# A change to a kernel

A Trainium2 kernel in Tile for eight cores. Each change is traced through the code before it is run; then its result is given, and at the end why.

## The inputs

From the reference program:

~~~python
kernel_name = 'mk_sandwich_d1_jaxref_r4_2019e7'
~~~

The reference program's inputs, by name, type and shape, before any split over the cores:

~~~text
L0_attn_x: bfloat16 [4, 1024, 512]
L0_attn_w_qkv: bfloat16 [1536, 512]
L0_attn_b_qkv: bfloat16 [1536]
L0_attn_w_out: bfloat16 [512, 512]
L0_attn_b_out: bfloat16 [512]
L0_ffn_router_weight: bfloat16 [8, 512]
L0_ffn_gate_up_proj: bfloat16 [8, 704, 512]
L0_ffn_down_proj: bfloat16 [8, 512, 352]
L0_ffn_sh_gate_w: bfloat16 [1408, 512]
L0_ffn_sh_up_w: bfloat16 [1408, 512]
L0_ffn_sh_down_w: bfloat16 [512, 1408]
L0_ffn_shared_gate_w: bfloat16 [1, 512]
~~~

## The kernel

This version passes the check below.

~~~python
import math
import ml_dtypes
import numpy as np
from concourse import bass, mybir
from concourse.libnrt import PhysicalAddress, get_dma_mask_from_physical, logical_to_physical_core_id
ALL = ("core_a", "core_b", "hbm")
BF = mybir.dt.bfloat16
HF = mybir.dt.float16
F32 = mybir.dt.float32
U32 = mybir.dt.uint32
I32 = mybir.dt.int32
ACT = mybir.ActivationFunctionType
ALU = mybir.AluOpType
AX = mybir.AxisListType
RG = [list(range(8))]
EPS = 1e-5
NT = 15
ROW = 514
FAR = 1 << 20
def input_shard_spec():
    return {
        "L0_attn_x": (("core_a", "core_b"), "hbm", None),
        "L0_ffn_gate_up_proj": (ALL, None, None),
        "L0_ffn_down_proj": (ALL, None, None),
        "L0_ffn_sh_gate_w": (ALL, None),
        "L0_ffn_sh_up_w": (ALL, None),
        "L0_ffn_sh_down_w": (ALL, None),
    }
def _consts():
    n_h = 16
    start = 2.0 ** (-(2.0 ** (-(math.log2(n_h) - 3))))
    slope = np.array([start ** (i + 1) for i in range(n_h)], dtype=np.float64)
    lam = np.exp(-slope)
    pos = np.arange(128, dtype=np.float64)
    diff = pos[None, :] - pos[:, None]
    mask = np.zeros((128, 4, 4, 128))
    qdec = np.zeros((128, 4, 128))
    lamn = np.zeros((128, 4, 4, 32))
    kdec = np.zeros((128, 16))
    for g in range(4):
        for j in range(4):
            h = 4 * g + j
            mask[:, j, g, :] = np.where(diff >= 0, lam[h] ** np.maximum(diff, 0), 0.0)
            qdec[32 * j : 32 * j + 32, g, :] = lam[h] ** (pos + 1.0)
            kdec[:, h] = lam[h] ** (127.0 - pos)
            for n in range(4):
                lamn[32 * j : 32 * j + 32, n, g, :] = lam[h] ** (128.0 * n)
    hf = np.float16
    ident_h = np.eye(128).astype(hf)
    upper = (pos[:, None] < pos[None, :]).astype(hf)
    ones_h = np.ones((128, 128), hf)
    hfc = np.concatenate(
        [ident_h, qdec.reshape(128, 512).astype(hf), upper, ones_h, mask.reshape(128, 2048).astype(hf)], axis=1
    )
    bfc = np.eye(128).astype(ml_dtypes.bfloat16)
    odd = np.zeros((128, 8))
    odd[:, 1::2] = 1.0
    iota8 = np.tile(np.arange(8.0), (128, 1))
    e = np.arange(8)
    tri = np.tile(((e[None, :] < e[:, None]) * 128.0).reshape(1, 64), (128, 1))
    thr = np.tile(np.arange(4) * 128.0, (128, 1))
    jv = np.tile(np.arange(16.0) * 128.0, (128, 1))
    fc = np.concatenate([lamn.reshape(128, 512), kdec, odd, iota8, tri, thr, jv], axis=1).astype(np.float32)
    pair = (np.arange(2)[None, :, None] * 512 + np.arange(4)[None, None, :] * 128 + np.arange(128)[:, None, None])
    pair = pair.reshape(128, 8).astype(np.uint32)
    init = np.zeros((128, ROW // 2), np.uint32)
    init[:, ROW // 2 - 1] = FAR
    return hfc, bfc, fc, pair, init
def kernel(tc, ins, outs):
    nc = tc.nc
    PE = mybir.EngineType.PE
    out = outs[0]
    x = ins["L0_attn_x"]
    hfc_np, bfc_np, fc_np, pair_np, init_np = _consts()
    hfc_d = nc.inline_tensor(hfc_np, name="hfc")
    bfc_d = nc.inline_tensor(bfc_np, name="bfc")
    fc_d = nc.inline_tensor(fc_np, name="fc")
    pair_d = nc.inline_tensor(pair_np, name="pairc")
    init_d = nc.inline_tensor(init_np, name="initc")
    hS = nc.dram_tensor("hS", [NT * 128, ROW], HF)
    yD = nc.dram_tensor("yD", [1024, 512], BF)
    with (
        tc.sbuf_pool(name="per", bufs=1) as per,
        tc.sbuf_pool(name="wk", bufs=2) as wk,
        tc.psum_pool(name="ps", bufs=4) as ps,
    ):
        att_cm = tc.sbuf_pool(name="att", bufs=1)
        att = att_cm.__enter__()
        pid = nc.vector.partition_id()
        def psum(shape, dt, name):
            return ps.tile(shape, dt, tag="ps", name=name)
        def psum2(shape, dt, name):
            return ps.tile(shape, dt, tag="sc", name=name)
        order = tc.manual_schedule()
        order.__enter__()
        xs = per.tile([128, 4, 512], BF, name="xs")
        xv = x[:, :, :].rearrange("a (t p) h -> p (a t) h", p=128)
        nc.sync.dma_start(out=xs[:, 0:1], in_=xv[:, 0:1])
        nc.scalar.dma_start(out=xs[:, 1:2], in_=xv[:, 1:2])
        nc.sync.dma_start(out=xs[:, 2:4], in_=xv[:, 2:4])
        hfc = per.tile([128, 2944], HF, name="hfc_s")
        nc.sync.dma_start(out=hfc[:, 0:128], in_=hfc_d[:, 0:128])
        b12 = att.tile([12, 128], BF, name="b12")
        nc.scalar.dma_start(out=b12[:], in_=ins["L0_attn_b_qkv"][:].rearrange("(a b) -> a b", a=12))
        bfc = per.tile([128, 128], BF, name="bfc_s")
        nc.scalar.dma_start(out=bfc[:], in_=bfc_d[:, :])
        wqkv = per.tile([128, 4, 1536], BF, tag="wqkv", name="wqkv")
        for part in (1, 2, 0):
            sl = slice(part * 512, part * 512 + 512)
            nc.sync.dma_start_transpose(out=wqkv[:, :, sl], in_=ins["L0_attn_w_qkv"][sl, :])
        vbias = att.tile([128, 512], BF, name="vbias")
        nc.sync.dma_start(out=vbias[:], in_=ins["L0_attn_b_qkv"][1024:1536].unsqueeze(0).broadcast_to([128, 512]))
        fc = per.tile([128, 512 + 16 + 8 + 8 + 64 + 4 + 16], F32, name="fc_s")
        nc.sync.dma_start(out=fc[:], in_=fc_d[:, :])
        m_gu = att.tile([128, 4, 2, 176], BF, name="m_gu")
        nc.sync.dma_start_transpose(out=m_gu[:, :, 0, :], in_=ins["L0_ffn_sh_gate_w"][:, :])
        nc.sync.dma_start_transpose(out=m_gu[:, :, 1, :], in_=ins["L0_ffn_sh_up_w"][:, :])
        m_egu = att.tile([128, 4, 704], BF, name="m_egu")
        nc.sync.dma_start_transpose(out=m_egu[:], in_=ins["L0_ffn_gate_up_proj"][0, :, :])
        m_sd = per.tile([128, 11, 64], BF, name="m_sd")
        nc.sync.dma_start_transpose(out=m_sd[:], in_=ins["L0_ffn_sh_down_w"][:, :])
        wout = att.tile([128, 4, 512], BF, name="wout")
        nc.sync.dma_start_transpose(out=wout[:], in_=ins["L0_attn_w_out"][:, :])
        nc.sync.dma_start(out=hfc[:, 128:2944], in_=hfc_d[:, 128:2944])
        ednat = att.tile([128, 4, 352], BF, name="ednat")
        nc.sync.dma_start(
            out=ednat[:], in_=ins["L0_ffn_down_proj"][0, :, :].rearrange("(a p) i -> p a i", p=128)
        )
        rwn = att.tile([9, 512], BF, name="rwn")
        nc.sync.dma_start(out=rwn[0:8, :], in_=ins["L0_ffn_router_weight"][:, :])
        nc.sync.dma_start(out=rwn[8:9, :], in_=ins["L0_ffn_shared_gate_w"][:, :])
        obias = att.tile([1, 512], BF, name="obias")
        nc.sync.dma_start(out=obias[:], in_=ins["L0_attn_b_out"][:].rearrange("(a b) -> a b", a=1))
        pairt = per.tile([128, 8], U32, name="pairt")
        nc.sync.dma_start(out=pairt[:], in_=pair_d[:, :])
        initt = att.tile([128, ROW // 2], U32, name="initt")
        nc.sync.dma_start(out=initt[:], in_=init_d[:, :])
        ident = hfc[:, 0:128]
        qdec = hfc[:, 128:640].rearrange("p (g c) -> p g c", g=4)
        upper = hfc[:, 640:768]
        ones_h = hfc[:, 768:896]
        mask = hfc[:, 896:2944].rearrange("p (a b) -> p a b", a=4)
        lamn = fc[:, 0:512]
        kdec = fc[:, 512:528]
        oddt = fc[:, 528:536]
        iota8 = fc[:, 536:544]
        tri = fc[:, 544:608].rearrange("p (a b) -> p a b", a=8)
        thr = fc[:, 608:612]
        jv = fc[:, 612:628]
        neghalf = per.tile([128, 4], F32, name="neghalf")
        nc.gpsimd.memset(neghalf[:], -0.5)
        ones = per.tile([1, 128], BF, name="ones")
        nc.gpsimd.memset(ones[:], 1.0)
        bd = att.tile([128, 4, 4, 128], HF, name="bd")
        nc.gpsimd.memset(bd[:], 0.0)
        sloc = att.tile([128, 5, 128], F32, name="sloc")
        nc.gpsimd.memset(sloc[:, 0, :], 0.0)
        nc.scalar.activation(sloc[:, 4, 0:1], sloc[:, 0, 0:1], ACT.Silu)
        warm = psum([128, 512], F32, "warm")
        for _ in range(10):
            nc.tensor.matmul(warm[:], bd[:, 0, 0, :], bd[:, 0].rearrange("p g f -> p (g f)"), start=True, stop=True)
        a_gu = per.tile([128, 8, 8, 176], BF, name="a_gu")
        a_egu = per.tile([128, 8, 4, 704], BF, name="a_egu")
        a_ed = per.tile([128, 8, 3, 512], BF, name="a_ed")
        a_st = per.tile([128, 8, 128], HF, name="a_st")
        m_ed = att.tile([128, 3, 512], BF, name="m_ed")
        m_st = per.tile([128, 128], HF, name="m_st")
        def rstd_of(var, rstd, k):
            ve = wk.tile([128, k], F32, tag=f"ve{k}", name="ve")
            nc.vector.tensor_scalar_add(ve[:], var, EPS)
            nc.gpsimd.tensor_tensor(out=rstd, in0=ve[:], in1=neghalf[:, 0:k], op=ALU.pow)
        def stats(src, mv):
            st = wk.tile([128, 6], F32, tag="st", name="st", bufs=4)
            nc.vector.bn_stats(out=st[:], in_=src)
            nc.vector.bn_aggr(out=mv, in_=st[:])
        u = per.tile([128, 4, 512], F32, name="u")
        sh2 = per.tile([128, 4], F32, name="sh2")
        hT = per.tile([128, 4, 512], HF, name="hT")
        rw_s = per.tile([128, 4, 16], BF, name="rw_s")
        sig = per.tile([128, 4], F32, name="sig")
        w12 = per.tile([128, 2, 4], F32, name="w12")
        posu = per.tile([128, 2, 4], U32, name="posu")
        ej = per.tile([1, 16], I32, name="ej")
        if True:
            zk = att.tile([128, 2 * 4 * ROW], HF, tag="zk", name="zk")
            zT = zk[:, 0:2048].rearrange("p (a b) -> p a b", a=4)
            kd = zk[:, 2048:4096].rearrange("p (a b) -> p a b", a=4)
            mv1 = att.tile([128, 4, 2], F32, name="mv1")
            rs1 = att.tile([128, 4], F32, name="rs1")
            zs = []
            def znorm(t):
                z = wk.tile([128, 512], HF, tag="z", name="z", bufs=4)
                nc.vector.tensor_scalar(
                    out=z[:], in0=xs[:, t, :], scalar1=mv1[:, t, 0:1], scalar2=rs1[:, t : t + 1],
                    op0=ALU.subtract, op1=ALU.mult,
                )
                zs.append(z)
            stats(xs[:, 0, :], mv1[:, 0, :])
            stats(xs[:, 1, :], mv1[:, 1, :])
            rstd_of(mv1[:, 0:2, 1], rs1[:, 0:2], 2)
            stats(xs[:, 2, :], mv1[:, 2, :])
            stats(xs[:, 3, :], mv1[:, 3, :])
            rstd_of(mv1[:, 2:4, 1], rs1[:, 2:4], 2)
            for t in range(4):
                znorm(t)
            cc_cm = tc.collective(
                replica_groups=RG,
                shared_outs=[a_gu[:], a_egu[:], a_ed[:], a_st[:], m_gu[:], m_egu[:], m_sd[:]],
                sems=4,
            )
            cc = cc_cm.__enter__()
            sems = cc.sems
            def bcast(k, dst, src, pattern, cc=cc, sems=sems):
                inc = cc.remote_dma_broadcast_einops(dst, src, remote_sem=sems[k], repeat=pattern)
                cc.wait_inc(sems[k], inc, acquire=[dst])
            bt = psum2([128, 12], BF, "bt")
            nc.tensor.transpose(bt[:], b12[:], bfc[0:12, 0:12])
            bcol = att.tile([128, 12], F32, name="bcol")
            nc.scalar.copy(bcol[:], bt[:])
            for t in range(4):
                tp = psum([128, 4, 128], HF, "tp")
                for hc in range(4):
                    nc.tensor.transpose(tp[:, hc, :], zs[t][:, hc * 128 : hc * 128 + 128], ident)
                if t < 3:
                    nc.scalar.copy(zT[:, :, t * 128 : t * 128 + 128], tp[:])
                else:
                    nc.vector.tensor_copy(zT[:, :, t * 128 : t * 128 + 128], tp[:])
            qT = att.tile([128, 4, 512], HF, name="qT")
            qdT = att.tile([128, 4, 512], HF, name="qdT")
            kT = att.tile([128, 4, 512], HF, name="kT")
            vv = att.tile([128, 4, 512], HF, name="vv")
            for g in range(4):
                pk = psum2([128, 512], F32, "pk")
                for hc in range(4):
                    nc.tensor.matmul(
                        pk[:], wqkv[:, hc, 512 + g * 128 : 640 + g * 128], zT[:, hc, :], start=hc == 0, stop=hc == 3
                    )
                nc.scalar.activation(kT[:, g, :], pk[:], ACT.Identity, bias=bcol[:, 4 + g : 5 + g])
            def vproj(t):
                pv = psum([128, 512], F32, "pv")
                for hc in range(4):
                    nc.tensor.matmul(
                        pv[:], zT[:, hc, t * 128 : t * 128 + 128], wqkv[:, hc, 1024:1536], start=hc == 0, stop=hc == 3
                    )
                nc.vector.tensor_tensor(out=vv[:, t, :], in0=pv[:], in1=vbias[:], op=ALU.add)
            def kdecay(n):
                tk = psum2([128, 16, 32], HF, "tk")
                for g in range(4):
                    nc.tensor.transpose(
                        tk[:, 4 * g : 4 * g + 4, :].rearrange("p a b -> p (a b)"), kT[:, g, n * 128 : n * 128 + 128], ident
                    )
                nc.vector.tensor_tensor(
                    out=kd[:, n, :].rearrange("p (h d) -> p h d", h=16),
                    in0=tk[:],
                    in1=kdec.unsqueeze(2).broadcast_to([128, 16, 32]),
                    op=ALU.mult,
                )
            def qproj(g, half):
                ts = slice(half * 256, half * 256 + 256)
                pq = psum([128, 256], F32, "pq")
                for hc in range(4):
                    nc.tensor.matmul(
                        pq[:], wqkv[:, hc, g * 128 : g * 128 + 128], zT[:, hc, ts], start=hc == 0, stop=hc == 3
                    )
                nc.scalar.activation(qT[:, g, ts], pq[:], ACT.Identity, bias=bcol[:, g : g + 1])
            def qdecay(half):
                ts = slice(half * 256, half * 256 + 256)
                for g in range(4):
                    nc.vector.tensor_tensor(
                        out=qdT[:, g, ts].rearrange("p (n c) -> p n c", n=2),
                        in0=qT[:, g, ts].rearrange("p (n c) -> p n c", n=2),
                        in1=qdec[:, g : g + 1, :].broadcast_to([128, 2, 128]),
                        op=ALU.mult,
                    )
            vproj(0)
            for t in range(1, 4):
                kdecay(t - 1)
                vproj(t)
            kdecay(3)
            qproj(0, 0)
            qproj(1, 0)
            up = psum2([128, 4, 4, 32], F32, "up")
            for n in range(4):
                for h in range(16):
                    hs = slice(h * 32, h * 32 + 32)
                    j = h % 4
                    nc.tensor.matmul(
                        up[32 * j : 32 * j + 32, n, h // 4, :], kd[:, n, hs], vv[:, n, hs], start=True, stop=True
                    )
            qproj(2, 0)
            qproj(3, 0)
            nc.vector.tensor_copy(sloc[:, 1, :], up[:, 0].rearrange("p g d -> p (g d)"))
            for n in range(1, 4):
                tmp = wk.tile([128, 128], F32, tag="stmp", name="stmp")
                nc.vector.tensor_mul(tmp[:], sloc[:, n, :], lamn[:, 128:256])
                nc.vector.tensor_add(sloc[:, n + 1, :], tmp[:], up[:, n].rearrange("p g d -> p (g d)"))
            nc.vector.tensor_copy(m_st[:], sloc[:, 4, :])
            bcast(1, a_st[:], m_st[:], "R p f -> S p R f")
            bcast(0, a_gu[:], m_gu[:].rearrange("p a b k -> p (a b) k"), "R p a k -> S p a R k")
            par = att.tile([128, 1], F32, name="par")
            nc.vector.tensor_copy(par[:], oddt[:, bass.ds(pid, 1)])
            mvo = att.tile([128, 4, 2], F32, name="mvo")
            r2 = att.tile([128, 4], F32, name="r2")
            mvu = att.tile([128, 4, 2], F32, name="mvu")
            r3 = att.tile([128, 4], F32, name="r3")
            sTms, oaccs, aTs, pos_ = {}, {}, {}, {}
            def scores(n):
                cs = slice(n * 128, n * 128 + 128)
                sTm = sTms[n] = att.tile([128, 4, 512], HF, tag="sTm", name="sTm", bufs=2)
                sc = [psum2([128, 4, 128], F32, f"sc{j}") for j in range(4)]
                for j in range(4):
                    rw = slice(32 * j, 32 * j + 32)
                    for g in range(4):
                        nc.tensor.matmul(sc[j][:, g, :], kT[rw, g, cs], qT[rw, g, cs], start=True, stop=True)
                for j in range(4):
                    src = sc[j][:].rearrange("p g c -> p (g c)")
                    if j:
                        raw = att.tile([128, 512], HF, tag="raw", name="raw", bufs=2)
                        nc.scalar.copy(raw[:], src)
                        nc.vector.tensor_tensor(out=sTm[:, j, :], in0=raw[:], in1=mask[:, j, :], op=ALU.mult)
                    else:
                        nc.vector.tensor_tensor(out=sTm[:, j, :], in0=src, in1=mask[:, j, :], op=ALU.mult)
            def intra(n):
                oacc = oaccs[n] = psum([128, 4, 128], F32, "oacc")
                for j in (0, 1, 2, 3):
                    for g in range(4):
                        h = 4 * g + j
                        nc.tensor.matmul(
                            oacc[32 * j : 32 * j + 32, g, :],
                            vv[:, n, h * 32 : h * 32 + 32],
                            sTms[n][:, j, g * 128 : g * 128 + 128],
                            start=g == 0, stop=False, skip_group_check=True,
                        )
            def states():
                carry = att.tile([128, 4, 128], F32, name="carry")
                nc.vector.scalar_tensor_tensor(
                    out=carry[:],
                    in0=a_st[:, bass.ds(pid & 6, 1), :].broadcast_to([128, 4, 128]),
                    scalar=par[:],
                    in1=lamn.rearrange("p (n f) -> p n f", n=4),
                    op0=ALU.mult, op1=ALU.mult,
                )
                tot = att.tile([128, 4, 128], HF, name="tot")
                nc.vector.tensor_add(tot[:], carry[:], sloc[:, 0:4])
                for j in range(4):
                    rw = slice(32 * j, 32 * j + 32)
                    dst = bd[rw].rearrange("p n g f -> p (n g) f")[:, :, 32 * j : 32 * j + 32]
                    src = tot[rw].rearrange("p n (g d) -> p (n g) d", g=4)
                    if j < 3:
                        nc.vector.tensor_copy(dst, src)
                    else:
                        nc.scalar.copy(dst, src)
            def inter(n):
                cs = slice(n * 128, n * 128 + 128)
                for g in range(4):
                    nc.tensor.matmul(
                        oaccs[n][:, g, :], bd[:, n, g, :], qdT[:, g, cs], start=False, stop=g == 3, skip_group_check=True
                    )
                aT = aTs[n] = att.tile([128, 4, 128], HF, tag="aT", name="aT", bufs=2)
                nc.scalar.copy(aT[:], oaccs[n][:])
            def proj(t):
                po = pos_[t] = psum([128, 512], F32, "po")
                nc.tensor.matmul(po[:], ones[:], obias[:], start=True, stop=False)
                for g in range(4):
                    nc.tensor.matmul(po[:], aTs[t][:, g, :], wout[:, g, :], start=False, stop=g == 3)
                stats(po[:], mvo[:, t, :])
                rstd_of(mvo[:, t, 1:2], r2[:, t : t + 1], 1)
            def resid(t):
                nc.vector.scalar_tensor_tensor(
                    out=u[:, t, :], in0=pos_[t][:], scalar=r2[:, t : t + 1], in1=xs[:, t, :], op0=ALU.mult, op1=ALU.add
                )
                stats(u[:, t, :], mvu[:, t, :])
                rstd_of(mvu[:, t, 1:2], r3[:, t : t + 1], 1)
            nms = {}
            def norm(t):
                nm = wk.tile([128, 1], F32, tag="nm", name="nm")
                nc.vector.scalar_tensor_tensor(
                    out=nm[:], in0=mvu[:, t, 0:1], scalar=-1.0, in1=r3[:, t : t + 1], op0=ALU.mult, op1=ALU.mult
                )
                nc.scalar.activation(
                    hrow[:, 0, t, 0:512], u[:, t, :], ACT.Identity, bias=nm[:], scale=r3[:, t : t + 1]
                )
                nc.vector.scalar_tensor_tensor(
                    out=sh2[:, t : t + 1], in0=mvo[:, t, 0:1], scalar=-1.0, in1=r2[:, t : t + 1],
                    op0=ALU.mult, op1=ALU.mult,
                )
                nc.gpsimd.tensor_copy(hrow[:, 1, t, 0:512], hrow[:, 0, t, 0:512])
            def htrans(t):
                tp2 = psum([128, 4, 128], HF, "tp2")
                for hc in range(4):
                    nc.tensor.transpose(tp2[:, hc, :], hrow[:, 0, t, hc * 128 : hc * 128 + 128], ident)
                nc.scalar.copy(hT[:, :, t * 128 : t * 128 + 128], tp2[:])
            gv = a_gu[:].rearrange("p a r k -> p a (r k)")
            acts = []
            def shared_gu(half, lo, hi):
                if not acts:
                    acts.append(per.tile([128, 11, 512], BF, tag="wqkv", name="act"))
                act = acts[0]
                ts = slice(half * 256, half * 256 + 256)
                for b in range(lo, hi):
                    bs = slice(b * 128, b * 128 + 128)
                    pg = psum2([128, 256], F32, "pg")
                    pu = psum2([128, 256], F32, "pu")
                    for hc in range(4):
                        nc.tensor.matmul(pg[:], gv[:, 2 * hc, bs], hT[:, hc, ts], start=hc == 0, stop=hc == 3)
                    for hc in range(4):
                        nc.tensor.matmul(pu[:], gv[:, 2 * hc + 1, bs], hT[:, hc, ts], start=hc == 0, stop=hc == 3)
                    sg = wk.tile([128, 256], BF, tag="sg", name="sg", bufs=2)
                    nc.scalar.activation(sg[:], pg[:], ACT.Silu)
                    nc.vector.tensor_mul(act[:, b, ts], pu[:], sg[:])
            def own_down():
                for b, lo in enumerate((0, 128, 224)):
                    td = psum([128, 4, 128], BF, "td")
                    for a in range(4):
                        nc.tensor.transpose(td[:, a, :], ednat[:, a, lo : lo + 128], bfc[:])
                    nc.scalar.copy(m_ed[:, b, :], td[:].rearrange("p a b -> p (a b)"))
                nc.gpsimd.memset(m_ed[0:32, 2, :], 0.0)
                rT = psum([128, 4, 16], BF, "rT")
                for hc in range(4):
                    nc.tensor.transpose(rT[:, hc, 0:9], rwn[:, hc * 128 : hc * 128 + 128], bfc[0:9, 0:9])
                nc.scalar.copy(rw_s[:, :, 0:9], rT[:, :, 0:9])
            hrow_t = att.tile([128, 2 * 4 * ROW], HF, tag="zk", name="hrow")
            hrow = hrow_t[:].rearrange("p (k t r) -> p k t r", k=2, t=4)
            nc.gpsimd.tensor_copy(
                hrow.rearrange("p k t r -> p (k t) r")[:, :, 512:514].bitcast(U32), pairt[:].unsqueeze(2)
            )
            scores(0)
            qproj(0, 1)
            qproj(1, 1)
            qdecay(0)
            qproj(2, 1)
            scores(1)
            qproj(3, 1)
            intra(0)
            states()
            inter(0)
            intra(1)
            qdecay(1)
            scores(2)
            inter(1)
            proj(0)
            nc.scalar.dma_start(
                out=hS[:, :].rearrange("(j p) r -> p j r", p=128),
                in_=initt[:].bitcast(HF).unsqueeze(1).broadcast_to([128, NT, ROW]),
            )
            scores(3)
            resid(0)
            intra(2)
            proj(1)
            inter(2)
            bcast(2, a_egu[:], m_egu[:], "R p a k -> S p R a k")
            norm(0)
            intra(3)
            resid(1)
            proj(2)
            inter(3)
            htrans(0)
            norm(1)
            resid(2)
            proj(3)
            htrans(1)
            norm(2)
            resid(3)
            shared_gu(0, 0, 2)
            htrans(2)
            norm(3)
            shared_gu(0, 2, 4)
            htrans(3)
            own_down()
            bcast(3, a_ed[:], m_ed[:], "R p a k -> S p R a k")
            lg = psum([128, 4, 16], F32, "lg")
            for t in range(4):
                for hc in range(4):
                    nc.tensor.matmul(
                        lg[:, t, 0:9], hT[:, hc, t * 128 : t * 128 + 128], rw_s[:, hc, 0:9], start=hc == 0, stop=hc == 3
                    )
            ls = att.tile([128, 4, 16], F32, name="ls")
            nc.vector.tensor_copy(ls[:, :, 0:9], lg[:, :, 0:9])
            mx = att.tile([128, 4, 8], F32, name="mx")
            mi = att.tile([128, 4, 8], U32, name="mi")
            for t in range(4):
                nc.vector.max(out=mx[:, t, :], in_=ls[:, t, 0:8])
                nc.vector.max_index(out=mi[:, t, :], in_max=mx[:, t, :], in_values=ls[:, t, 0:8])
            mif = att.tile([128, 2, 4], F32, name="mif")
            nc.vector.tensor_copy(mif[:], mi[:, :, 0:2].rearrange("p t k -> p k t"))
            oh = att.tile([128, 2, 4, 8], F32, name="oh")
            nc.vector.tensor_tensor(
                out=oh[:].rearrange("p k t e -> p (k t) e"),
                in0=iota8.unsqueeze(1).broadcast_to([128, 8, 8]),
                in1=mif[:].rearrange("p k t -> p (k t)").unsqueeze(2).broadcast_to([128, 8, 8]),
                op=ALU.is_equal,
            )
            ms = att.tile([128, 4, 8], HF, name="ms")
            nc.vector.tensor_add(ms[:], oh[:, 0], oh[:, 1])
            shared_gu(0, 4, 6)
            rk = psum([128, 8, 8], F32, "rk")
            rkv = rk[:].rearrange("p a b -> p (a b)")
            msv = ms[:].rearrange("p a b -> p (a b)")
            tt = psum([128, 8], F32, "tt")
            for t in range(4):
                nc.tensor.matmul(tt[:], ones_h, ms[:, t, :], start=t == 0, stop=t == 3)
            nc.tensor.matmul(rkv[:, 0:32], upper, msv, start=True, stop=False, skip_group_check=True)
            for s in range(1, 4):
                nc.tensor.matmul(
                    rkv[:, 8 * s : 32], ones_h, msv[:, 0 : 32 - 8 * s], start=False, stop=s == 3, skip_group_check=True
                )
            cmp_ = att.tile([128, 8, 4], F32, name="cmp_")
            nc.vector.tensor_tensor(
                out=cmp_[:], in0=tt[:].unsqueeze(2).broadcast_to([128, 8, 4]),
                in1=thr.unsqueeze(1).broadcast_to([128, 8, 4]), op=ALU.is_gt,
            )
            ntl = att.tile([128, 8], F32, name="ntl")
            nc.vector.tensor_reduce(out=ntl[:], in_=cmp_[:], axis=AX.X, op=ALU.add)
            cs_ = att.tile([128, 8, 8], F32, name="cs_")
            nc.vector.tensor_tensor(out=cs_[:], in0=tri, in1=ntl[:].unsqueeze(1).broadcast_to([128, 8, 8]), op=ALU.mult)
            base = att.tile([128, 8], F32, name="base")
            nc.vector.tensor_reduce(out=base[:], in_=cs_[:], axis=AX.X, op=ALU.add)
            slot = att.tile([128, 4, 8], F32, name="slot")
            nc.vector.tensor_tensor(
                out=slot[:], in0=rk[:, 0:4, :], in1=base[:].unsqueeze(1).broadcast_to([128, 4, 8]), op=ALU.add
            )
            prod = att.tile([128, 2, 4, 8], F32, name="prod")
            nc.vector.tensor_tensor(
                out=prod[:].rearrange("p k t e -> p k (t e)"),
                in0=oh[:].rearrange("p k t e -> p k (t e)"),
                in1=slot[:].rearrange("p t e -> p (t e)").unsqueeze(1).broadcast_to([128, 2, 32]),
                op=ALU.mult,
            )
            posf = att.tile([128, 8], F32, name="posf")
            nc.vector.tensor_reduce(
                out=posf[:], in_=prod[:].rearrange("p k t e -> p (k t) e"), axis=AX.X, op=ALU.add
            )
            nc.vector.tensor_copy(posu[:].rearrange("p k t -> p (k t)"), posf[:])
            order.__exit__(None, None, None)
            scat = []
            for t in range(4):
                for k in range(2):
                    i = nc.gpsimd.indirect_dma_start(
                        out=hS[:, :],
                        out_offset=bass.IndirectOffsetOnAxis(ap=posu[:, k, t : t + 1], axis=0),
                        in_=hrow[:, k, t, :],
                        in_offset=None,
                    )
                    for p in scat:
                        tc.declare_no_dep(i.ins, p.ins, reason="slots are unique")
                    scat.append(i)
            shared_gu(0, 6, 11)
            ende = att.tile([1, 8], F32, name="ende")
            nc.vector.scalar_tensor_tensor(
                out=ende[:], in0=ntl[0:1], scalar=128.0, in1=base[0:1], op0=ALU.mult, op1=ALU.add
            )
            ecmp = att.tile([1, 16, 8], F32, name="ecmp")
            nc.vector.tensor_tensor(
                out=ecmp[:], in0=ende[:].unsqueeze(1).broadcast_to([1, 16, 8]),
                in1=jv[0:1].unsqueeze(2).broadcast_to([1, 16, 8]), op=ALU.is_le,
            )
            ejf = att.tile([1, 16], F32, name="ejf")
            nc.vector.tensor_reduce(out=ejf[:], in_=ecmp[:], axis=AX.X, op=ALU.add)
            nc.vector.tensor_scalar_min(ej[:], ejf[:], 7.0)
            dm = att.tile([128, 4], F32, name="dm")
            nc.vector.tensor_sub(dm[:], mx[:, :, 0], mx[:, :, 1])
            th = att.tile([128, 8], F32, name="th")
            nc.scalar.activation(th[:, 0:4], dm[:], ACT.Tanh, scale=0.5)
            nc.scalar.activation(th[:, 4:8], ls[:, :, 8], ACT.Tanh, scale=0.5)
            nc.vector.tensor_scalar(out=w12[:, 0], in0=th[:, 0:4], scalar1=0.5, scalar2=0.5, op0=ALU.mult, op1=ALU.add)
            nc.vector.tensor_scalar(out=w12[:, 1], in0=th[:, 0:4], scalar1=-0.5, scalar2=0.5, op0=ALU.mult, op1=ALU.add)
            nc.vector.tensor_scalar(out=sig[:], in0=th[:, 4:8], scalar1=0.5, scalar2=0.5, op0=ALU.mult, op1=ALU.add)
            shared_gu(1, 0, 11)
        cc_cm.__exit__(None, None, None)
        att_cm.__exit__(None, None, None)
        ffn_cm = tc.sbuf_pool(name="ffn", bufs=1, reuse_waits="tile")
        ffn = ffn_cm.__enter__()
        a_sd = ffn.tile([128, 11, 8, 64], BF, name="a_sd")
        if True:
            act = acts[0]
            dg = ffn.tile([128, 2, 4, 128], HF, name="dg")
            for k in range(2):
                for t in range(4):
                    nc.vector.tensor_scalar_mul(dg[:, k, t, :], ident, w12[:, k, t : t + 1])
            XT = ffn.tile([128, 4, NT * 128], HF, name="XT")
            ids = ffn.tile([128, NT, 2], HF, name="ids")
            tick = ffn.tile([1, 4], HF, name="tick")
            for q, (lo, hi) in enumerate(((0, 256), (256, 640), (640, 1280), (1280, 1920))):
                nc.sync.dma_start_transpose(out=XT[:, :, lo:hi], in_=hS[lo:hi, 0:512])
                nc.vector.tensor_copy(tick[:, q : q + 1], XT[0:1, 0, lo : lo + 1])
                if q == 0:
                    nc.scalar.dma_start(out=ids[:], in_=hS[:, 512:514].rearrange("(j p) r -> p j r", p=128))
            _, evals = nc.values_load_multi_w_load_instructions(
                ej[0:1, 0:NT], engines=[PE], min_val=0, max_val=7,
                skip_runtime_bounds_check_because="ej counts experts and is clamped to 7",
            )
            ats = {}
            def gate_up(j):
                e = evals[j]
                eg = psum2([128, 352], F32, "eg")
                eu = psum2([128, 352], F32, "eu")
                for hc in range(4):
                    nc.tensor.matmul(
                        eg[:], XT[:, hc, j * 128 : j * 128 + 128], a_egu[:, bass.ds(e, 1), hc, 0:352], start=hc == 0, stop=hc == 3
                    )
                for hc in range(4):
                    nc.tensor.matmul(
                        eu[:], XT[:, hc, j * 128 : j * 128 + 128], a_egu[:, bass.ds(e, 1), hc, 352:704], start=hc == 0, stop=hc == 3
                    )
                es = ffn.tile([128, 352], BF, tag="es", name="es", bufs=3)
                nc.scalar.activation(es[:], eg[:], ACT.Silu)
                at = ats[j] = ffn.tile([128, 352], BF, tag="at", name="at", bufs=3)
                nc.vector.tensor_mul(at[:], eu[:], es[:])
            yscat, aT2s = [], {}
            def atrans(j):
                ap_ = psum([128, 3, 128], BF, "ap_")
                for b, lo in enumerate((0, 128, 224)):
                    nc.tensor.transpose(ap_[:, b, :], ats[j][:, lo : lo + 128], bfc[:])
                aT2 = aT2s[j] = ffn.tile([128, 3, 128], BF, tag="aT2", name="aT2", bufs=3)
                nc.vector.tensor_copy(aT2[:], ap_[:])
            def down(j):
                e = evals[j]
                py = psum([128, 512], F32, "py")
                for b in range(3):
                    nc.tensor.matmul(py[:], aT2s[j][:, b, :], a_ed[:, bass.ds(e, 1), b, :], start=b == 0, stop=b == 2)
                ys = ffn.tile([128, 512], BF, tag="ys", name="ys", bufs=4)
                nc.scalar.copy(ys[:], py[:])
                i = nc.gpsimd.indirect_dma_start(
                    out=yD[:, :],
                    out_offset=bass.IndirectOffsetOnAxis(ap=ids[:, j, :].bitcast(U32), axis=0),
                    in_=ys[:],
                    in_offset=None,
                    bounds_check=1023,
                    oob_is_err=False,
                )
                for p in yscat:
                    tc.declare_no_dep(i.ins, p.ins, reason="pair rows are unique")
                yscat.append(i)
            for j in range(NT):
                gate_up(j)
                if j == 0:
                    cc2 = tc.collective(replica_groups=RG, shared_outs=[a_sd[:], tick[:]], sems=1)
                    cc = cc2.__enter__()
                    bcast(0, a_sd[:], m_sd[:], "R p a k -> S p a R k", cc, cc.sems)
                    cc2.__exit__(None, None, None)
                if j >= 1:
                    atrans(j - 1)
                if j >= 2:
                    down(j - 2)
            atrans(NT - 1)
            down(NT - 2)
        a_out = a_egu[:].rearrange("p a b c -> p (a b c)")[:, 0:16384].rearrange("p (t r h) -> p t r h", t=4, r=8)
        with tc.collective(replica_groups=RG, shared_outs=[a_out], sems=4) as cc:
            sems = cc.sems
            Y = ffn.tile([128, 2, 4, 512], BF, name="Y")
            yv = yD[:, :].rearrange("(k t p) h -> p k t h", k=2, p=128)
            shs = {}
            def shared_down(t):
                pd = psum2([128, 512], F32, "pd")
                for b in range(11):
                    nc.tensor.matmul(
                        pd[:], act[:, b, t * 128 : t * 128 + 128], a_sd[:, b].rearrange("p r k -> p (r k)"),
                        start=b == 0, stop=b == 10,
                    )
                s_ = shs[t] = ffn.tile([128, 512], BF, tag="shs", name="s_", bufs=4)
                nc.scalar.activation(s_[:], pd[:], ACT.Identity, scale=sig[:, t : t + 1])
            ov = out[:, :, :].rearrange("b (s t p) h -> t p (b s) h", s=2, p=128)
            pfs, yos = {}, {}
            mv4 = ffn.tile([128, 4, 2], F32, name="mv4")
            r4 = ffn.tile([128, 4], F32, name="r4")
            def combine(t):
                pf = pfs[t] = psum([128, 512], F32, "pf")
                nc.tensor.matmul(pf[:], bfc[:], shs[t][:], start=True, stop=False)
                for k in range(2):
                    nc.tensor.matmul(pf[:], dg[:, k, t, :], Y[:, k, t, :], start=False, stop=k == 1)
                stats(pf[:], mv4[:, t, :])
                rstd_of(mv4[:, t, 1:2], r4[:, t : t + 1], 1)
            def emit(t):
                nb = wk.tile([128, 1], F32, tag="nm", name="nb")
                nc.vector.scalar_tensor_tensor(
                    out=nb[:], in0=mv4[:, t, 0:1], scalar=-1.0, in1=r4[:, t : t + 1], op0=ALU.mult, op1=ALU.mult
                )
                nc.vector.tensor_add(nb[:], nb[:], sh2[:, t : t + 1])
                fn = ffn.tile([128, 512], F32, tag="fn", name="fn", bufs=2)
                nc.scalar.activation(fn[:], pfs[t][:], ACT.Identity, bias=nb[:], scale=r4[:, t : t + 1])
                nc.vector.tensor_add(a_out[:, t, 0], fn[:], u[:, t, :])
                for arm in tc.SwitchCoreId([mybir.EngineType.Pool, mybir.EngineType.SP]):
                    rank = arm.logical % 8
                    chip = [
                        logical_to_physical_core_id(arm.logical - rank + r, arm.node_id_4, trn_type="TRN2")
                        for r in range(8)
                    ]
                    if rank:
                        pa = PhysicalAddress.from_phys(chip[0], node_id=arm.node_id_4)
                        cc.remote_dma(
                            a_out[:, t, rank], a_out[:, t, 0], remote_sem=sems[t], pid=pa.pnc, routing_id=pa.rid,
                            dma_engine_mask=get_dma_mask_from_physical(chip[rank], chip[0]),
                        )
                    else:
                        if t == 0:
                            cc.wait_entry_barrier(synchronizes=[a_out[:, :, 1:8]])
                        inc = sum(get_dma_mask_from_physical(c, chip[0]).bit_count() for c in chip[1:])
                        cc.wait_inc(sems[t], inc, acquire=[a_out[:, t, 1:8]])
                        nc.sync.dma_start(out=ov[t], in_=a_out[:, t])
            down(NT - 1)
            for t in range(4):
                nc.sync.dma_start(out=Y[:, :, t, :], in_=yv[:, :, t, :])
            with tc.manual_schedule(engines={PE, mybir.EngineType.Activation, mybir.EngineType.DVE}):
                shared_down(0)
                shared_down(1)
                combine(0)
                shared_down(2)
                combine(1)
                emit(0)
                shared_down(3)
                combine(2)
                emit(1)
                combine(3)
                emit(2)
                emit(3)
        ffn_cm.__exit__(None, None, None)
~~~

## The check

Each version is built for the chip and then run in the instruction-level simulator with its race detector on. The run must end, and the outputs must be finite and agree with the reference within bounds. A version can fail by a data race, a semaphore race, a deadlock, NaN or inf, wrong values, a read of memory that it has not written, or a refusal by the build. The simulator fills memory that was never written with NaN and refuses most reads of bytes that still belong to an earlier tile. Tile gives a tile its slot at its first write; tiles of one tag take their slots in the order in which the code first writes them, while other ready work may be reordered; a deadlock over slots is found when the kernel is built.

## Change 1, to the kernel above

~~~diff
--- before.py
+++ after.py
@@ -63,8 +63,7 @@
     fc = np.concatenate([lamn.reshape(128, 512), kdec, odd, iota8, tri, thr, jv], axis=1).astype(np.float32)
     pair = (np.arange(2)[None, :, None] * 512 + np.arange(4)[None, None, :] * 128 + np.arange(128)[:, None, None])
     pair = pair.reshape(128, 8).astype(np.uint32)
-    init = np.zeros((128, ROW // 2), np.uint32)
-    init[:, ROW // 2 - 1] = FAR
+    init = np.full((128, NT), FAR, np.uint32)
     return hfc, bfc, fc, pair, init
 def kernel(tc, ins, outs):
     nc = tc.nc
@@ -117,11 +116,12 @@
         nc.sync.dma_start_transpose(out=m_gu[:, :, 1, :], in_=ins["L0_ffn_sh_up_w"][:, :])
         m_egu = att.tile([128, 4, 704], BF, name="m_egu")
         nc.sync.dma_start_transpose(out=m_egu[:], in_=ins["L0_ffn_gate_up_proj"][0, :, :])
+        nc.sync.dma_start(out=hfc[:, 896:2944], in_=hfc_d[:, 896:2944])
         m_sd = per.tile([128, 11, 64], BF, name="m_sd")
         nc.sync.dma_start_transpose(out=m_sd[:], in_=ins["L0_ffn_sh_down_w"][:, :])
         wout = att.tile([128, 4, 512], BF, name="wout")
         nc.sync.dma_start_transpose(out=wout[:], in_=ins["L0_attn_w_out"][:, :])
-        nc.sync.dma_start(out=hfc[:, 128:2944], in_=hfc_d[:, 128:2944])
+        nc.sync.dma_start(out=hfc[:, 128:896], in_=hfc_d[:, 128:896])
         ednat = att.tile([128, 4, 352], BF, name="ednat")
         nc.sync.dma_start(
             out=ednat[:], in_=ins["L0_ffn_down_proj"][0, :, :].rearrange("(a p) i -> p a i", p=128)
@@ -133,8 +133,10 @@
         nc.sync.dma_start(out=obias[:], in_=ins["L0_attn_b_out"][:].rearrange("(a b) -> a b", a=1))
         pairt = per.tile([128, 8], U32, name="pairt")
         nc.sync.dma_start(out=pairt[:], in_=pair_d[:, :])
-        initt = att.tile([128, ROW // 2], U32, name="initt")
-        nc.sync.dma_start(out=initt[:], in_=init_d[:, :])
+        nc.sync.dma_start(
+            out=hS[:, 512:514].rearrange("(j p) r -> p j r", p=128),
+            in_=init_d[:, :].bitcast(HF).rearrange("p (j r) -> p j r", r=2),
+        )
         ident = hfc[:, 0:128]
         qdec = hfc[:, 128:640].rearrange("p (g c) -> p g c", g=4)
         upper = hfc[:, 640:768]
@@ -173,7 +175,7 @@
             st = wk.tile([128, 6], F32, tag="st", name="st", bufs=4)
             nc.vector.bn_stats(out=st[:], in_=src)
             nc.vector.bn_aggr(out=mv, in_=st[:])
-        u = per.tile([128, 4, 512], F32, name="u")
+        u = per.tile([128, 4, 512], HF, name="u")
         sh2 = per.tile([128, 4], F32, name="sh2")
         hT = per.tile([128, 4, 512], HF, name="hT")
         rw_s = per.tile([128, 4, 16], BF, name="rw_s")
@@ -297,8 +299,11 @@
             nc.vector.tensor_copy(m_st[:], sloc[:, 4, :])
             bcast(1, a_st[:], m_st[:], "R p f -> S p R f")
             bcast(0, a_gu[:], m_gu[:].rearrange("p a b k -> p (a b) k"), "R p a k -> S p a R k")
+            bcast(2, a_egu[:], m_egu[:], "R p a k -> S p R a k")
             par = att.tile([128, 1], F32, name="par")
             nc.vector.tensor_copy(par[:], oddt[:, bass.ds(pid, 1)])
+            lamp = att.tile([128, 512], HF, name="lamp")
+            nc.scalar.activation(lamp[:], lamn, ACT.Copy, scale=par[:])
             mvo = att.tile([128, 4, 2], F32, name="mvo")
             r2 = att.tile([128, 4], F32, name="r2")
             mvu = att.tile([128, 4, 2], F32, name="mvu")
@@ -306,7 +311,12 @@
             sTms, oaccs, aTs, pos_ = {}, {}, {}, {}
             def scores(n):
                 cs = slice(n * 128, n * 128 + 128)
-                sTm = sTms[n] = att.tile([128, 4, 512], HF, tag="sTm", name="sTm", bufs=2)
+                if n < 2:
+                    sTm = sTms[n] = att.tile([128, 4, 512], HF, name=f"sTm{n}")
+                else:
+                    if n == 2:
+                        sTms["late"] = per.tile([128, 2, 4, 512], HF, tag="wqkv", name="sTm_late")
+                    sTm = sTms[n] = sTms["late"][:, n - 2]
                 sc = [psum2([128, 4, 128], F32, f"sc{j}") for j in range(4)]
                 for j in range(4):
                     rw = slice(32 * j, 32 * j + 32)
@@ -314,12 +324,10 @@
                         nc.tensor.matmul(sc[j][:, g, :], kT[rw, g, cs], qT[rw, g, cs], start=True, stop=True)
                 for j in range(4):
                     src = sc[j][:].rearrange("p g c -> p (g c)")
-                    if j:
+                    if True:
                         raw = att.tile([128, 512], HF, tag="raw", name="raw", bufs=2)
                         nc.scalar.copy(raw[:], src)
                         nc.vector.tensor_tensor(out=sTm[:, j, :], in0=raw[:], in1=mask[:, j, :], op=ALU.mult)
-                    else:
-                        nc.vector.tensor_tensor(out=sTm[:, j, :], in0=src, in1=mask[:, j, :], op=ALU.mult)
             def intra(n):
                 oacc = oaccs[n] = psum([128, 4, 128], F32, "oacc")
                 for j in (0, 1, 2, 3):
@@ -332,24 +340,19 @@
                             start=g == 0, stop=False, skip_group_check=True,
                         )
             def states():
-                carry = att.tile([128, 4, 128], F32, name="carry")
-                nc.vector.scalar_tensor_tensor(
-                    out=carry[:],
-                    in0=a_st[:, bass.ds(pid & 6, 1), :].broadcast_to([128, 4, 128]),
-                    scalar=par[:],
-                    in1=lamn.rearrange("p (n f) -> p n f", n=4),
-                    op0=ALU.mult, op1=ALU.mult,
-                )
-                tot = att.tile([128, 4, 128], HF, name="tot")
-                nc.vector.tensor_add(tot[:], carry[:], sloc[:, 0:4])
+                carry = att.tile([128, 4, 128], HF, name="carry")
+                nc.vector.tensor_tensor(
+                    out=carry[:], in0=a_st[:, bass.ds(pid & 6, 1), :].broadcast_to([128, 4, 128]),
+                    in1=lamp[:].rearrange("p (n f) -> p n f", n=4), op=ALU.mult,
+                )
                 for j in range(4):
                     rw = slice(32 * j, 32 * j + 32)
-                    dst = bd[rw].rearrange("p n g f -> p (n g) f")[:, :, 32 * j : 32 * j + 32]
-                    src = tot[rw].rearrange("p n (g d) -> p (n g) d", g=4)
-                    if j < 3:
-                        nc.vector.tensor_copy(dst, src)
-                    else:
-                        nc.scalar.copy(dst, src)
+                    nc.vector.tensor_tensor(
+                        out=bd[rw].rearrange("p n g f -> p (n g) f")[:, :, 32 * j : 32 * j + 32],
+                        in0=carry[rw].rearrange("p n (g d) -> p (n g) d", g=4),
+                        in1=sloc[rw, 0:4].rearrange("p n (g d) -> p (n g) d", g=4),
+                        op=ALU.add,
+                    )
             def inter(n):
                 cs = slice(n * 128, n * 128 + 128)
                 for g in range(4):
@@ -425,39 +428,34 @@
                 hrow.rearrange("p k t r -> p (k t) r")[:, :, 512:514].bitcast(U32), pairt[:].unsqueeze(2)
             )
             scores(0)
-            qproj(0, 1)
-            qproj(1, 1)
+            for g in range(4):
+                qproj(g, 1)
             qdecay(0)
-            qproj(2, 1)
             scores(1)
-            qproj(3, 1)
+            own_down()
+            bcast(3, a_ed[:], m_ed[:], "R p a k -> S p R a k")
             intra(0)
+            qdecay(1)
             states()
+            scores(2)
             inter(0)
             intra(1)
-            qdecay(1)
-            scores(2)
             inter(1)
             proj(0)
-            nc.scalar.dma_start(
-                out=hS[:, :].rearrange("(j p) r -> p j r", p=128),
-                in_=initt[:].bitcast(HF).unsqueeze(1).broadcast_to([128, NT, ROW]),
-            )
             scores(3)
+            proj(1)
             resid(0)
             intra(2)
-            proj(1)
             inter(2)
-            bcast(2, a_egu[:], m_egu[:], "R p a k -> S p R a k")
+            proj(2)
             norm(0)
+            resid(1)
             intra(3)
-            resid(1)
-            proj(2)
             inter(3)
+            proj(3)
             htrans(0)
             norm(1)
             resid(2)
-            proj(3)
             htrans(1)
             norm(2)
             resid(3)
@@ -466,8 +464,6 @@
             norm(3)
             shared_gu(0, 2, 4)
             htrans(3)
-            own_down()
-            bcast(3, a_ed[:], m_ed[:], "R p a k -> S p R a k")
             lg = psum([128, 4, 16], F32, "lg")
             for t in range(4):
                 for hc in range(4):
@@ -582,9 +578,8 @@
             tick = ffn.tile([1, 4], HF, name="tick")
             for q, (lo, hi) in enumerate(((0, 256), (256, 640), (640, 1280), (1280, 1920))):
                 nc.sync.dma_start_transpose(out=XT[:, :, lo:hi], in_=hS[lo:hi, 0:512])
-                nc.vector.tensor_copy(tick[:, q : q + 1], XT[0:1, 0, lo : lo + 1])
-                if q == 0:
-                    nc.scalar.dma_start(out=ids[:], in_=hS[:, 512:514].rearrange("(j p) r -> p j r", p=128))
+                if q == 1:
+                    nc.sync.dma_start(out=ids[:], in_=hS[:, 512:514].rearrange("(j p) r -> p j r", p=128))
             _, evals = nc.values_load_multi_w_load_instructions(
                 ej[0:1, 0:NT], engines=[PE], min_val=0, max_val=7,
                 skip_runtime_bounds_check_because="ej counts experts and is clamped to 7",
@@ -634,6 +629,8 @@
             for j in range(NT):
                 gate_up(j)
                 if j == 0:
+                    for q, lo in enumerate((0, 256, 640, 1280)):
+                        nc.gpsimd.tensor_copy(tick[:, q : q + 1], XT[0:1, 0, lo : lo + 1])
                     cc2 = tc.collective(replica_groups=RG, shared_outs=[a_sd[:], tick[:]], sems=1)
                     cc = cc2.__enter__()
                     bcast(0, a_sd[:], m_sd[:], "R p a k -> S p a R k", cc, cc.sems)
@@ -704,13 +701,13 @@
                 shared_down(0)
                 shared_down(1)
                 combine(0)
+                emit(0)
                 shared_down(2)
                 combine(1)
-                emit(0)
+                emit(1)
                 shared_down(3)
                 combine(2)
-                emit(1)
+                emit(2)
                 combine(3)
-                emit(2)
                 emit(3)
         ffn_cm.__exit__(None, None, None)
~~~

### Trace

1. The hunks, in order.
 - `_consts`: `init` becomes `[128, 15]` U32 of FAR instead of `[128, 257]` with zeros and one FAR column.
 - Loads: `hfc[:, 896:2944]` (the mask) moves earlier, and `hfc[:, 128:896]` stays in the old place.
 - `initt` goes. A sync DMA writes only `hS[:, 512:514]`.
 - `u` becomes HF.
 - `bcast(2, ...)` moves up behind `bcast(0, ...)`. A new `lamp` is computed on ScalarE.
 - `scores`: tiles `sTm0` and `sTm1` in `att`, and `sTm_late` in `per` under tag `wqkv`. All four j go through `raw`.
 - `states`: `carry` is HF, `tot` goes, and four VectorE adds write `bd`.
 - Attention order: `qproj`, `own_down`, `bcast(3, ...)`, `proj` and `resid` move, and the full `hS` fill is removed.
 - `XT` loads: `ids` moves to sync at q == 1, and the `tick` copies move to gpsimd after `gate_up(0)`.
 - Tail: each `emit(t)` follows its `combine(t)`.

2. New init operand. `init_d[:, :].bitcast(HF)` is `[128, 30]`, and with r=2 it becomes `[128, 15, 2]`. The destination `hS[:, 512:514]` with p=128 is also `[128, 15, 2]`. Row j*128+p receives FAR in columns 512 and 513, which is where U32 column 256 used to land. The id half is right, and the `ids` DMA finds every row's id written, either FAR or a pair number.

3. What became of columns 0:512 of `hS`? The removed DMA wrote all `[128, NT, ROW]`. The only remaining writers are the eight scatters `in_=hrow[:, k, t, :]`, each writing 128 rows, which makes 8 * 128 = 1024 rows. The rows number NT * 128 = 1920, so at least 896 rows have no writer of columns 0:512 on any schedule. The slots come from `base` plus rank, each expert rounded up to 128, so the gaps lie at the end of each expert's last block and after the final expert.

4. Who reads those columns? `nc.sync.dma_start_transpose(out=XT[:, :, lo:hi], in_=hS[lo:hi, 0:512])` covers 0:256, 256:640, 640:1280 and 1280:1920, so all 1920 rows. The unwritten ones hold the simulator's NaN fill, and `XT` columns for gap slots become NaN.

5. Does the NaN stay in gap rows? In `gate_up`, the stationary operand is a block of `XT` whose columns are tokens, so `eg` and `eu` have one NaN partition per gap token and finite partitions elsewhere. `Silu` and `tensor_mul` keep it within rows of `at`, though NaN is already present in PSUM and SBUF.
 - `atrans` then runs `nc.tensor.transpose(ap_[:, b, :], ats[j][:, lo : lo + 128], bfc[:])`, where the token is the contracted partition. The Trainium skill's TensorE page gives a transpose as `out = in.T @ identity`. Read as arithmetic, NaN * 0 spreads through the feature row to valid tokens of a partly filled block. Read as pure movement, it stays in the gap columns. The page does not settle this for NaN.
 - In `down`, ids of FAR exceed `bounds_check=1023` and those rows are dropped. Under pure movement the outputs would be finite, but NaN still occurs on the way in `XT`, `eg`, `at` and `py`.

6. `sTm_late` under tag `wqkv`, bufs 1. Sizes per partition are 12288 for `wqkv`, 8192 for `sTm_late` and 11264 for `act`, so the slot does not grow. Does anything still read `wqkv` when `scores(2)` writes? The last reader is `qproj(3, 1)`, issued before `scores(1)`. `act` is first written in `shared_gu(0, 0, 2)`, after `intra(3)`, the last read of `sTm_late`. First writes follow code order, so no slot cycle forms.

7. PSUM tag `ps`, four slots. From `intra(0)` the sequence is oacc0, oacc1, po0, po1, oacc2, po2, oacc3, po3, tp2. For oacc3 there is po0's slot, freed by `resid(0)`, and for po3 there is po1's, freed by `resid(1)`, which precedes `intra(3)`. For the second tp2 there is po2's, freed by `resid(2)` before `htrans(1)`. At most two `po` and one accumulator live together. The `td` and `rT` tiles are drained by ScalarE copies before. `aT` with bufs=2: `inter(2)` needs `proj(0)` done and `inter(3)` needs `proj(1)`, both earlier in order. No cycle.

8. `hrow` shares tag `zk` with `zT`, and its first write on gpsimd must wait for `qproj(3, 1)`. Could `m_ed`'s memset or `bcast(3, ...)` behind it block that? PE reaches `qproj(3, 1)` through `scores(0)` and ScalarE copies, none of which needs gpsimd's later work. Each core issues a broadcast before its own wait on it, in the same order 1, 0, 2, 3, so peers do not wait in a ring.

9. `states`. `lamp` is `lamn` scaled by `par`, a `[128, 1]` pointer, written on ScalarE before use. `carry` and `sloc` are both read from `rw`, and `bd` is written at the same partitions, so the two SBUF inputs start in one quadrant. Even cores get zero carry. The values equal the former sum up to fp16 rounding, and `u` in HF adds rounding near 2^-11. Neither rounding is large beside the BF operands.

10. `own_down` early. `ednat`, `rwn` and `bfc` are loaded in advance, and `rw_s` is first read by `lg`, much later. The mask load and `hfc[:, 128:896]` together cover 128:2944, so no constant is lost. `att` shrinks: `initt` (1028 bytes) and `tot` (1024) go and `carry` loses 1024, against 1024 for `lamp`.

11. `tick` and the tail. The four gpsimd copies read one element of each `XT` quarter and precede `tc.collective(... shared_outs=[a_sd[:], tick[:]])`, so the broadcast still follows all transposes. `emit(t)` before `combine(t+1)` leaves fewer `pf` tiles live. rank 0's wait for tile t depends only on peers' sends of tile t, which need no later tile from rank 0. No deadlock there.

12. Weighing. Slots, semaphores and operand forms hold. The certain fault is step 3: 896 or more rows of `hS[:, 0:512]` are read by the `XT` transposes without any writer. In a simulator that fills such memory with NaN, this is expected to show as NaN, at the latest in the gate-up products or spread by `atrans`. The alternative name is a refused unwritten read. A pass remains possible only if contained NaN in discarded rows is tolerated.

Verdict before the run: it produces NaN or inf (chance of passing: 21 in 100).

### Result

The version produced NaN or inf.

~~~text
concourse.bass_interp.WorkerFailure: Worker process crashed during simulation: 1 (exit code 1), 2 (exit code 1), 3 (exit code 1), 4 (exit code 1), 5 (exit code 1), 6 (exit code 1), 7 (exit code 1), 8 (exit code 1)
Worker 1 raised bass_rust.NonfiniteError: hS has 1536 nan elements, 1.171875%
(The other workers' errors are in this exception's `raised`, and on stderr.)
~~~

## Trying a fix

Steps 3 and 4 found it. The 1536 nan elements are three 512-wide rows; 1.171875% makes the read 131072 elements, the 256 x 512 of `hS[0:256, 0:512]`. A repair must write columns 0:512 before the scatters; the zeroed `bd` supplies them without restoring `initt`.

~~~diff
--- before.py
+++ after.py
@@ -156,4 +156,8 @@
         bd = att.tile([128, 4, 4, 128], HF, name="bd")
         nc.gpsimd.memset(bd[:], 0.0)
+        nc.sync.dma_start(
+            out=hS[:, 0:512].rearrange("(j p) r -> p j r", p=128),
+            in_=bd[:, 0].rearrange("p g f -> p (g f)").unsqueeze(1).broadcast_to([128, NT, 512]),
+        )
         sloc = att.tile([128, 5, 128], F32, name="sloc")
         nc.gpsimd.memset(sloc[:, 0, :], 0.0)
~~~

The fill writes 15 * 128 = 1920 rows of 512 zeros, so with the id load every element of `hS` is defined before the scatters. `states` must wait for the DMA to read `bd[:, 0]`, which Tile orders; no SBUF is added. For its data the DMA waits only for an early memset. The remaining risk is a fault after the first `XT` read: fp16 rounding in `u`, or a race around the moved broadcasts or `tick`. Chance of passing: 85 in 100.

The patched version passed the check.

The run confirms that defining columns 0:512 ends the nan error and that no second fault shows in the simulator; the patched version was not run on a chip. The patch cures the fault and keeps the direct id load and the dropped `initt`. It puts back the 1920-row fill of columns 0:512 that change 1 had removed, now from `bd`, so the `bd` writes in `states` wait for the fill's reads. A zero tile of its own would spare that wait.

## Why change 1 failed

The rule is the check's own: memory that was never written holds NaN, and a DMA load of it as float fails, even where the rows are later discarded. Before the change the full-row fill, zeros in columns 0:512 and FAR in the id, ran ahead of the scatters and defined the gap rows.

FAR ids make `bounds_check=1023` with `oob_is_err=False` drop those rows. Whether a stale NaN could cross rows in the PE transpose stays open here, so the printed code does not show whether old contents could do harm on a chip.

The trace in hindsight. The forecast was right, and steps 3 and 4 decided it.

The result settles where the NaN is met: in `hS` itself, likely on the first `XT` load, so the spread through `atrans` that step 5 left open was not reached. It also answers the doubt in step 12: NaN in discarded rows is not tolerated.

The orders, slots and broadcasts examined in steps 6 to 11 stand unchanged in the patched version, which passed the check, except that the `bd` writes of step 9 now also wait for the fill.

To carry over. When a change narrows the initial fill of a scatter buffer to some columns, count the rows the scatters write against the rows later loads read, for every column range loaded.
